# A change to a kernel

A Trainium2 kernel in raw Bass. Each change is traced through the code before it is run; then its result is given, and at the end why.

## The inputs

The reference program's inputs, by name, type and shape:

~~~text
x: float32 [16, 56, 128]
ctx_1024: float32 [16, 1500, 128]
L0_attn_Wqk_t: float32 [128, 128]
L0_attn_Wv_t: float32 [128, 128]
L0_attn_Wo_t: float32 [128, 128]
L0_attn_tau_t: float32 [16, 1, 1]
L0_attn_Wqk_c: float32 [128, 128]
L0_attn_Wv_c: float32 [128, 128]
L0_attn_Wo_c: float32 [128, 128]
L0_attn_tau_c: float32 [8, 1, 1]
L0_attn_ln1_w: float32 [128]
L0_attn_ln1_b: float32 [128]
L0_attn_ln2_w: float32 [128]
L0_attn_ln2_b: float32 [128]
L0_attn_gamma1: float32 [128]
L0_attn_gamma2: float32 [128]
L0_xattn_wq: float32 [128, 128]
L0_xattn_bq: float32 [128]
L0_xattn_wk: float32 [128, 128]
L0_xattn_bk: float32 [128]
L0_xattn_wv: float32 [128, 128]
L0_xattn_bv: float32 [128]
L0_xattn_wo: float32 [128, 128]
L0_xattn_bo: float32 [128]
L0_ffn_gate_w: float32 [8, 128]
L0_ffn_wg: float32 [8, 512, 128]
L0_ffn_wu: float32 [8, 512, 128]
L0_ffn_wd: float32 [8, 128, 512]
~~~

## The kernel

This version passes the check below. Parts that the changes do not touch are left out, as marked.

~~~python
from contextlib import ExitStack
import numpy as np
import concourse.bass as bass
from concourse import mybir
F32 = mybir.dt.float32
F32R = mybir.dt.float32r
ALU = mybir.AluOpType
ACT = mybir.ActivationFunctionType
AX = mybir.AxisListType
B, N, D, S = 16, 56, 128, 1500
H, DH = 16, 8
CH, CD = 8, 16
E, I = 8, 512
EPS = 1e-5
PAIRS = B // 2
PITCH = 64
HQ = H * N
HALF = HQ // 2
# ... lines 19 to 28 left out
MATS = ["Wqk_t", "Wv_t", "Wo_t", "Wqk_c", "Wv_c", "Wo_c", "wq", "wk", "wv", "wo0", "wo1", "wo2", "wo3"]
ROWS = ["gamma1", "gamma2", "bv", "bo"]
COLS = ["ln1_w", "ln1_b", "ln2_w", "ln2_b", "bq", "bk", "tau_t", "tau_c"]
class Steps:
    def __init__(self, engine, sem):
        self.engine, self.sem, self.n = engine, sem, 0
    def mark(self, instruction):
        instruction.then_inc(self.sem, 1)
        self.n += 1
    def wait(self):
        self.engine.wait_ge(self.sem, self.n)
    def again(self, engine):
        self.engine = engine
        return self
def shape_constants():
# ... lines 44 to 47 left out
    quarter = (row[:, None] // DH % 4 == np.arange(4)[None, :]) * 1.0
    block = np.where(row[:, None] // CD == row[None, :] // CD, 0.0, OFF_BLOCK)
    before = np.broadcast_to((np.arange(E)[None, :] < np.arange(E)[:, None]) * 1.0, (128, E, E)).reshape(128, -1)
    parts = {"ident": ident, "den": den, "block": block,
             "ones": np.ones((128, 128)), "head": head, "quarter": quarter, "before": before}
# ... lines 53 to 58 left out
def build(nc, x_in, ctx_in, mats_in, rows_in, cols_in, gate_in, consts_in, const_at, wgu_in, wd_in, out):
    ctx = ExitStack()
    with ctx:
        def sb(name, shape, dt=F32):
            return ctx.enter_context(nc.sbuf_tensor(name, shape, dt))
        def sem(name):
            return ctx.enter_context(nc.semaphore(name))
        PS = ctx.enter_context(nc.psum_tensor("PS", [128, 8, 512], F32))
        X = sb("X", [128, PAIRS, D])
        mats = sb("mats", [128, len(MATS), D])
        rows = sb("rows", [128, len(ROWS), D])
        cols = sb("cols", [128, len(COLS)])
        gate = sb("gate", [128, E])
        consts = sb("consts", [128, consts_in.shape[1]])
        MAT = {n: mats[:, k, :] for k, n in enumerate(MATS)}
        ROW = {n: rows[:, k, :] for k, n in enumerate(ROWS)}
        COL = {n: cols[:, k:k + 1] for k, n in enumerate(COLS)}
        C = {n: consts[:, a:a + w] for n, (a, w) in const_at.items()}
# ... lines 77 to 82 stand in the diff
        x_loaded = sem("x_loaded")
        consts_loaded = sem("consts_loaded")
        weights_loaded = sem("weights_loaded")
        dve_steps = sem("dve_steps")
        moments_ready = sem("moments_ready")
# ... lines 88 to 94 stand in the diff
            step.wait()
# ... lines 96 to 112 stand in the diff
                body(2 * i + 1, 1, i)
                body(2 * i + 2, 0, i + 1)
            for n in range(count - 3, count):
                body(n, n % 2, n // 2)
        def exists(n, count):
            return not isinstance(n, int) or n < count
        def later(n, first):
            return not isinstance(n, int) or n >= first
        ctxT = sb("ctxT", [128, 2, S])
        k_full = sb("k_full", [128, S])
        k_hi = sb("k_hi", [128, 2, S], F32R)
        k_lo = sb("k_lo", [128, 2, S], F32R)
        max_turn = sb("max_turn", [128, 2, 128])
        values = sb("values", [KR, 2, KT, H // 2, 32])
# ... lines 127 to 143 left out
        def project_keys(pe, b, j, u, c, bank=MISC):
            if c == 0:
                pe.wait_ge(ctx_loaded[j], 16 * (u + 1))
            nc.tensor.matmul(bank[:, 0:KW], MAT["wk"], ctxT[:, j, KW * c:KW * c + KW], start=True, stop=True
                             ).then_inc(k_projected, 1)
        def project_values(pe, b, j, u, c, bank=MISC):
            if c == 0:
                pe.wait_ge(ctx_loaded[j], 16 * (u + 1))
            for t in range(4):
                k0 = KR * (4 * c + t)
                last = nc.tensor.matmul(bank[0:KR, 128 * t:128 * t + 128], ctxT[:, j, k0:k0 + KR], MAT["wv"],
# ... lines 155 to 161 left out
        def read_keys(act, b, j, u, c, bank=MISC):
# ... lines 163 to 165 left out
            k = slice(KW * c, KW * c + KW)
# ... lines 167 to 171 left out
        def split_keys(pool, b, j, u):
            if later(b, 2):
                pool.wait_ge(stack_loaded[j], 16 * STACK_DMAS * u)
            for c in range(KC):
                pool.wait_ge(k_ready, KC * b + c + 1)
                k = slice(KW * c, KW * c + KW)
                nc.gpsimd.tensor_tensor(k_lo[:, j, k], k_full[:, k], k_hi[:, j, k].bitcast(F32), ALU.subtract
                                        ).then_inc(k_lo_ready, 1)
        def read_values(dve, b, j, c, bank=MISC):
# ... lines 181 to 183 left out
            nc.vector.tensor_tensor(
                values[:, j, 4 * c:4 * c + 4, :, 0:2 * DH],
                bank[0:KR, :].rearrange("p (t g d) -> p t g d", t=4, g=H // 2),
                ROW["bv"][0:KR].rearrange("p (g d) -> p g d", g=H // 2).unsqueeze(1)
                .broadcast_to([KR, 4, H // 2, 2 * DH]), ALU.add).then_inc(v_ready, 1)
# ... lines 189 to 193 left out
        with s1:
            Z = sb1("Z", [128, PAIRS, D])
            Y = sb1("Y", [128, PAIRS, D])
            qkT = sb1("qkT", [128, PAIRS * 128])
            v_all = sb1("v_all", [N, B, D])
            coef = sb1("coef", [128, 3])
            scaled = sb1("scaled", [128, PAIRS * 128])
            squared = sb1("squared", [128, PAIRS * 128])
# ... lines 202 to 208 left out
            heads_out = sb1("heads_out", [128, 2, 2, 4 * PITCH])
            wo_quarter = sb1("wo_quarter", [128, 4, D])
            wo_scaled = sb1("wo_scaled", [128, 2, D])
            gram_left = sb1("gram_left", [128, B, D])
            gram_right = sb1("gram_right", [128, B, D])
            gram = sb1("gram", [128, B, D])
            gmin = sb1("gmin", [128, B])
            gsum = sb1("gsum", [128, B])
            z_ready = sem("z_ready")
            y_ready = sem("y_ready")
            y_turned = sem("y_turned")
# ... lines 220 to 225 stand in the diff
            v_all_ready = sem("v_all_ready")
            scaled_ready = sem("scaled_ready")
            blocks_dve = sem("blocks_dve")
            blocks_pool = sem("blocks_pool")
            logits_done = sem("logits_done")
            max_done = sem("max_done")
            shifted_ready = sem("shifted_ready")
            exp_ready = sem("exp_ready")
            sum_done = sem("sum_done")
            inverse_done = sem("inverse_done")
            probs_ready = sem("probs_ready")
# ... lines 237 to 258 left out
            def batch_block(src, p, e):
                v = src[:, :].rearrange("q (b n) -> q b n", n=PITCH)
# ... lines 261 to 263 left out
            QUARTER_MASK = C["quarter"].unsqueeze(2).broadcast_to([128, GH, N])
            with nc.Block() as block:
                @block.sync
                def _(sp):
                    sp.dma_start(X[:, :, :], x_in).then_inc(x_loaded, 16)
                    sp.dma_start(consts[:, :], consts_in).then_inc(consts_loaded, 16)
                    sp.dma_start(cols[:, :], cols_in).then_inc(consts_loaded, 16)
                    sp.dma_start(rows[:, :, :], rows_in).then_inc(consts_loaded, 16)
                    sp.dma_start(mats[:, :, :], mats_in).then_inc(weights_loaded, 16)
                    sp.dma_start(gate[:, :], gate_in).then_inc(weights_loaded, 16)
                    load_ctx(sp, 0, 0)
                    load_ctx(sp, 1, 1)
# ... lines 276 to 283 stand in the diff
                        if later(p, 2):
                            pool.wait_ge(logits_done, p - 1)
                        if later(p, 2):
                            for e in range(2):
                                nc.gpsimd.tensor_tensor(by_head(q_block[:, j, e, :]), batch_block(scaled, p, e),
                                                        QUARTER_MASK, ALU.mult)
                        for e in range(2):
                            last = nc.gpsimd.tensor_tensor(by_head(q_square[:, j, e, :]), batch_block(squared, p, e),
                                                           QUARTER_MASK, ALU.mult)
                        last.then_inc(blocks_pool, 1)
                    def scale_probs(p, j):
                        pool.wait_ge(inverse_done, p + 1)
                        tile = by_head(probs[:, p % PROBS, :])
                        nc.gpsimd.tensor_tensor(tile, tile, row_sum[:, j, :].unsqueeze(2).broadcast_to([128, H, N]), ALU.mult
                                                ).then_inc(probs_ready, 1)
                    for p in range(2):
# ... lines 300 to 305 stand in the diff
                        if p + 1 < PAIRS:
                            scale_probs(p + 1, (p + 1) % 2)
                    nc.gpsimd.memset(gram_left[:, :, :], -0.5).then_inc(left_filled, 1)
                    layernorm_power(pool, 2)
                    nc.gpsimd.memset(max_turn[:, :, :], 0.0)
                    split_keys(pool, 0, 0, 0)
# ... lines 312 to 317 stand in the diff
                        nc.scalar.activation(T[:, c * 512:(c + 1) * 512], PS[:, c, :], ACT.Identity,
                                             bias=COL["ln1_b"], scale=COL["ln1_w"]).then_inc(y_copied, 1)
                    for c in range(2):
                        act.wait_ge(qk_projected, c + 1)
                        nc.scalar.copy(qkT[:, c * 512:(c + 1) * 512], PS[:, 2 + c, :]).then_inc(qk_read, 1)
                    act.wait_ge(qk_read, 2)
# ... lines 324 to 335 stand in the diff
                            h0 = 8 * a + 4 * c
                            last = nc.scalar.copy(probsT[:, p % 2, h0:h0 + 4, :],
                                                  PS[0:N, 4 + c, :].rearrange("p (h n) -> p h n", h=4))
                        last.then_inc(turned_copied[a], 1)
                    def copy_heads(p):
                        act.wait_ge(pv1_done, p + 1)
                        nc.scalar.copy(heads_out[:, p % 2, :, :], HEADS.rearrange("p (e n) -> p e n", e=2)
                                       ).then_inc(pv1_copied, 1)
                    for p in range(PAIRS):
                        copy_turned(p, 0)
                        if p >= 1:
                            copy_heads(p - 1)
                        if p + 2 < PAIRS:
                            exp(p + 2)
                        copy_turned(p, 1)
                    copy_heads(PAIRS - 1)
                    for c in range(KC):
                        read_keys(act, 0, 0, 0, c)
                    for c in range(2):
                        act.wait_ge(y_turned, c + 3)
                        once = PS[:, c, :].rearrange("p (b n) -> p b n", n=PITCH).unsqueeze(2)
                        nc.scalar.activation(T2[:, 8 * c:8 * c + 8, :, :], once.broadcast_to([128, B // 2, 2, PITCH]),
                                             ACT.Identity, bias=COL["ln2_b"], scale=COL["ln2_w"]).then_inc(y_copied, 1)
                    for c in range(4):
                        act.wait_ge(qkc_projected, c + 1)
                        r = slice(PITCH, 2 * PITCH)
# ... lines 362 to 364 left out
                    for c in range(2):
                        act.wait_ge(vc_projected, c + 1)
                        nc.scalar.copy(qkT[:, c * 512:(c + 1) * 512], PS[:, 6 + c, :]).then_inc(vc_ready, 1)
                    for c in range(2):
                        act.wait_ge(gram_shift, c + 1)
                        for g in range(8 * c, 8 * c + 8):
                            last = nc.scalar.activation(gram[:, g, :], gram[:, g, :], ACT.Exp, bias=gmin[:, g:g + 1],
                                                        scale=-1.0, accum_out=gsum[:, g:g + 1])
                        last.then_inc(gram_exp, 1)
                    for c in range(2):
                        act.wait_ge(mixed, c + 1)
                        nc.scalar.copy(gram[:, 8 * c:8 * c + 8, :],
                                       PS[:, 2 * c:2 * c + 2, :].rearrange("p a (b d) -> p (a b) d", b=4)
                                       ).then_inc(mixed_copied, 1)
                @block.vector
                def _(dve):
# ... lines 381 to 399 stand in the diff
                                                           QUARTER_MASK, ALU.mult)
                        last.then_inc(blocks_dve, 1)
                    def by_group(tile):
                        return tile.rearrange("p (g h) -> p g h", g=GROUPS)
                    def shift(p, j):
                        dve.wait_ge(logits_done, p + 1)
                        logits = PS[:, 0:GROUPS, 0:GW].rearrange("p g (h n) -> p g h n", h=GH)
                        nc.vector.tensor_reduce(out=by_group(row_max[:, j, :]), in_=logits, axis=AX.X, op=ALU.max
                                                ).then_inc(max_done, 1)
                        dve.wait_ge(max_done, p + 1)
                        if p >= PROBS:
                            dve.wait_ge(turned, 4 * (p - PROBS + 1))
                        nc.vector.tensor_tensor(
                            probs[:, p % PROBS, :].rearrange("p (g h n) -> p g h n", g=GROUPS, h=GH), logits,
                            by_group(row_max[:, j, :]).unsqueeze(3).broadcast_to([128, GROUPS, GH, N]), ALU.subtract
                            ).then_inc(shifted_ready, 1)
                    def normalise(p, j):
                        dve.wait_ge(exp_ready, p + 1)
                        tile = by_head(probs[:, p % PROBS, :])
                        nc.vector.tensor_reduce(out=row_sum[:, j, :], in_=tile, axis=AX.X, op=ALU.add).then_inc(sum_done, 1)
                        dve.wait_ge(sum_done, p + 1)
                        nc.vector.reciprocal(row_sum[:, j, :], row_sum[:, j, :]).then_inc(inverse_done, 1)
# ... lines 422 to 439 stand in the diff
                                                ).then_inc(out1_added, 1)
                    for p in range(PAIRS):
                        if p + 1 < PAIRS:
                            normalise(p + 1, (p + 1) % 2)
                        if p >= 2:
# ... lines 445 to 450 stand in the diff
                    layernorm(dve, step, 2, Z, Y, y_ready)
                    step.mark(nc.vector.tensor_tensor(X[:, :, :], X[:, :, :], Z[:, :, :], ALU.add))
                    dve.wait_ge(left_filled, 1)
                    step.mark(nc.vector.memset(gram_left[PITCH // 2:PITCH, :, :], 0.0))
                    step.wait()
                    for c in range(4):
                        dve.wait_ge(qkc_projected, c + 1)
                        for side, r in ((gram_right, PITCH), (gram_left, N)):
                            last = nc.vector.tensor_copy(side[0:r, 4 * c:4 * c + 4, :],
                                                         PS[0:r, 2 + c, :].rearrange("p (b d) -> p b d", b=4))
                        last.then_inc(upper_ready, 1)
                    mask = C["block"].unsqueeze(1).broadcast_to([128, 8, D])
                    for c in range(2):
                        part = gram[:, 8 * c:8 * c + 8, :]
                        dve.wait_ge(gram_done, c + 1)
                        step.mark(nc.vector.scalar_tensor_tensor(
                            part, PS[:, 2 * c:2 * c + 2, :].rearrange("p a (b d) -> p (a b) d", b=4), coef[:, 2:3], mask,
                            ALU.mult, ALU.add))
                        step.wait()
                        nc.vector.tensor_reduce(out=gmin[:, 8 * c:8 * c + 8], in_=part, axis=AX.X, op=ALU.min
                                                ).then_inc(gram_shift, 1)
                    for c in range(2):
                        part, total = gram[:, 8 * c:8 * c + 8, :], gsum[:, 8 * c:8 * c + 8]
                        dve.wait_ge(gram_exp, c + 1)
                        step.mark(nc.vector.reciprocal(total, total))
                        step.wait()
                        nc.vector.tensor_tensor(part, part, total.unsqueeze(2).broadcast_to([128, 8, D]), ALU.mult
# ... lines 478 to 481 left out
                    for c in range(2):
                        dve.wait_ge(outc_done, c + 1)
                        nc.vector.tensor_tensor(X[:, 4 * c:4 * c + 4, :], X[:, 4 * c:4 * c + 4, :],
                                                PS[:, 4 + c, :].rearrange("p (b d) -> p b d", b=4), ALU.add
# ... lines 486 to 488 left out
                @block.tensor
                def _(pe):
                    def turn_tokens(number):
                        for c in range(2):
                            pe.wait_ge(y_ready, 2 * number + c + 1)
                            for p in range(4):
                                last = nc.tensor.transpose(PS[:, c, 128 * p:128 * p + 128], Y[:, 4 * c + p, :], C["ident"])
                            last.then_inc(y_turned, 1)
                    pe.wait_ge(consts_loaded, 48)
                    turn_tokens(0)
                    pe.wait_ge(weights_loaded, 32)
                    for c in range(2):
# ... lines 501 to 507 stand in the diff
                            mm.then_inc(v1_projected, 1)
                    def logit_products(p, j):
                        if not later(p, 2):
                            pe.wait_ge(blocks_dve, p + 1)
                        pe.wait_ge(blocks_pool, p + 1)
                        if later(p, 1):
                            pe.wait_ge(shifted_ready, p)
                        for g in range(GROUPS):
                            r = slice(32 * g, 32 * g + 32)
                            for e in range(2):
                                rows_ = slice(PITCH * e, PITCH * e + PITCH)
                                tokens = slice(128 * p + PITCH * e, 128 * p + PITCH * e + PITCH)
                                nc.tensor.matmul(PS[rows_, g, 0:GW], qkT[r, tokens],
                                                 q_block[r, j, e, :], start=True, stop=False)
                    def logit_squares(p, j):
                        for g in range(GROUPS):
                            r = slice(32 * g, 32 * g + 32)
                            for e in range(2):
                                last = nc.tensor.matmul(PS[PITCH * e:PITCH * e + PITCH, g, 0:GW],
                                                        C["ones"][r, 0:PITCH], q_square[r, j, e, :], start=False, stop=True)
                        last.then_inc(logits_done, 1)
                    def turn_probs(p, a):
# ... lines 530 to 535 left out
                        for h in range(8):
                            last = nc.tensor.transpose(PS[0:N, 4 + h // 4, 128 * (h % 4):128 * (h % 4) + 128],
                                                       probs[:, p % PROBS, (8 * a + h) * N:(8 * a + h + 1) * N], C["ident"])
                            if h % 4 == 3:
                                last.then_inc(turned, 1)
                    def attend(p):
                        pe.wait_ge(turned_copied[1], p + 1)
                        if p >= 1:
                            pe.wait_ge(pv1_copied, p)
                        for e in range(2):
                            for k in range(4):
                                last = nc.tensor.matmul(
                                    PS[32 * k:32 * k + 32, 6, 256 * e:256 * e + 256], v_all[:, 2 * p + e, 32 * k:32 * k + 32],
                                    probsT[:, p % 2, 4 * k:4 * k + 4, PITCH * e:PITCH * e + PITCH], start=True, stop=True)
# ... lines 550 to 556 stand in the diff
                                last = nc.tensor.matmul(PS[PITCH * e:PITCH * e + PITCH, 7, 0:D],
                                                        heads_out[:, p % 2, e, PITCH * k:PITCH * k + PITCH],
                                                        wo_quarter[:, k, :], start=(k == 0), stop=(k == 3))
                        last.then_inc(out1_done, 1)
# ... lines 561 to 568 stand in the diff
                            logit_squares(p + 2, p % 2)
                        turn_probs(p, 0)
                        if p >= 1:
                            attend(p - 1)
                        turn_probs(p, 1)
                        if p >= 1:
                            project_heads(p - 1)
                    attend(PAIRS - 1)
                    project_heads(PAIRS - 1)
                    pe.wait_ge(out1_added, PAIRS)
                    first_keys(pe, 0)
                    turn_tokens(1)
                    pe.wait_ge(y_copied, 4)
                    for b in range(B):
                        twice = T2[:, b, :, :].rearrange("p a n -> p (a n)")
                        mm = nc.tensor.matmul(PS[:, 2 + b // 4, 128 * (b % 4):128 * (b % 4) + 128], twice, MAT["Wqk_c"],
# ... lines 585 to 588 left out
                    for c in range(2):
                        nc.tensor.matmul(PS[:, 6 + c, :], MAT["Wv_c"], T2[:, 8 * c:8 * c + 8, 0, :], start=True, stop=True
                                         ).then_inc(vc_projected, 1)
                    for b in range(B):
                        if b % 4 == 0:
                            pe.wait_ge(squares_ready, b // 4 + 1)
                            pe.wait_ge(upper_ready, b // 4 + 1)
                        r = slice(0, PITCH + N)
                        mm = nc.tensor.matmul(PS[:, b // 4, 128 * (b % 4):128 * (b % 4) + 128], gram_left[r, b, :],
                                              gram_right[r, b, :], start=True, stop=True)
                        if b % 8 == 7:
                            mm.then_inc(gram_done, 1)
# ... lines 601 to 606 stand in the diff
                            last = nc.tensor.matmul(PS[:, g // 4, 128 * (g % 4):128 * (g % 4) + 128], gram[:, g, :],
                                                    wo_scaled[:, 1, :], start=True, stop=True)
                        last.then_inc(mixed, 1)
                    pe.wait_ge(mixed_copied, 2)
                    pe.wait_ge(vc_ready, 2)
                    for c in range(2):
                        for p in range(4 * c, 4 * c + 4):
                            for e in range(2):
                                last = nc.tensor.matmul(
                                    PS[PITCH * e:PITCH * e + PITCH, 4 + c, 128 * (p % 4):128 * (p % 4) + 128],
                                    qkT[:, 128 * p + PITCH * e:128 * p + PITCH * e + PITCH], gram[:, 2 * p + e, :],
# ... lines 618 to 621 left out
        w_gate_up = sb("w_gate_up", [128, 2, 2 * I])
        w_down = sb("w_down", [128, 2, IT, D])
# ... lines 624 to 634 left out
        with s2:
# ... lines 636 to 641 left out
            HALF_TILES = [slice(0, -(-HALF // 128)), slice(-(-HALF // 128), QT7)]
# ... lines 643 to 676 left out
            Y2 = q_all[:, :].rearrange("p (a d) -> p a d", a=PAIRS)
# ... lines 678 to 714 left out
            with nc.Block() as block:
                @block.sync
                def _(sp):
                    def load_stack(b, j):
# ... lines 719 to 722 left out
                        for q, part in enumerate((k_hi, k_lo, k_hi)):
                            for g in range(GROUPS):
                                sp.dma_start(k_stack[32 * q:32 * q + 32, j, g, :].bitcast(F32),
                                             part[32 * g:32 * g + 32, j, :].bitcast(F32)).then_inc(stack_loaded[j], 16)
                    def load_copies():
                        sp.wait_ge(q_split, 2)
                        for q, part in enumerate((q_hi[:, :].bitcast(F32), q_hi[:, :].bitcast(F32), q_all[:, :])):
                            for g in range(GROUPS):
                                sp.dma_start(q_copies[32 * q:32 * q + 32, g, :, :].bitcast(F32),
                                             part[32 * g:32 * g + 32].rearrange("p (b n) -> p b n", n=PITCH)
# ... lines 733 to 763 left out
                def _(pool):
                    nc.gpsimd.memset(ones_row, 1.0).then_inc(ones_ready, 1)
                    layernorm_power(pool, 3)
                    split_keys(pool, 1, 1, 0)
                    def blocks(b, j):
                        q = q_hi[:, :].bitcast(F32).rearrange("p (b n) -> p b n", n=PITCH)[:, bass.ds(b, 1), 0:N]
                        nc.gpsimd.tensor_tensor(q_block_hi[:, j, :].rearrange("p (h n) -> p h n", h=H),
                                                q.broadcast_to([128, H, N]),
                                                C["head"].unsqueeze(2).broadcast_to([128, H, N]), ALU.mult
                                                ).then_inc(q_blocks, 1)
                    def stack_queries(b, j):
                        lay = [SHIFT_ROW, GROUPS, GH, N]
                        own = C["quarter"][0:SHIFT_ROW, :].unsqueeze(1).unsqueeze(3).broadcast_to(lay)
                        nc.gpsimd.tensor_tensor(
                            q_stack[0:SHIFT_ROW, j, :].rearrange("p (g h n) -> p g h n", g=GROUPS, h=GH),
                            q_copies[:, :, bass.ds(b, 1), :].bitcast(F32).broadcast_to(lay), own, ALU.mult
# ... lines 780 to 796 left out
                def _(act):
                    for c in range(KC):
                        read_keys(act, 1, 1, 0, c)
                    for c in range(2):
                        act.wait_ge(y2_turned, c + 1)
                        nc.scalar.copy(T[:, c * 512:(c + 1) * 512], PS[:, c, :]).then_inc(y2_copied, 1)
                    def negate_rows(b, j, u, a):
# ... lines 804 to 806 left out
                        r = slice(0, HALF_TILES[a].stop - HALF_TILES[a].start)
                        nc.scalar.mul(neg_rows[r, j, a, :], turn_bank(b, a)[r, 0:128], -1.0).then_inc(rows_ready, 1)
                    def exps(b, t):
# ... lines 810 to 812 left out
                        nc.scalar.activation(P[:, t % RING, :].rearrange("p (a n) -> p a n", a=2),
                                             PS[0:KR, 2 * (t % 2):2 * (t % 2) + 2, 0:HALF], ACT.Exp).then_inc(p_ready, 1)
                    def copy_sums(b):
                        act.wait_ge(pv_done, KT * (b + 1))
                        act.wait_ge(o_scaled, b + 1)
                        nc.scalar.copy(heads_sum[:, :], OSUM).then_inc(o_copied, 1)
# ... lines 819 to 833 left out
                def _(dve):
                    step = steps_of["dve"].again(dve)
                    layernorm(dve, step, 3, X, Y2, y2_ready)
                    dve.wait_ge(y2_ready, 2)
                    nc.vector.tensor_tensor(X[:, :, :], X[:, :, :], ROW["bo"].unsqueeze(1).broadcast_to([128, PAIRS, D]),
                                            ALU.add).then_inc(o_scaled, 1)
                    projected = PS[:, 2:4, :].rearrange("p a n -> p (a n)")
                    for c, part in enumerate((slice(0, 2 * PITCH), slice(2 * PITCH, B * PITCH))):
                        dve.wait_ge(q_projected, c + 1)
                        step.mark(nc.vector.tensor_scalar(q_all[:, part], projected[:, part], COL["bq"], DH ** -0.5,
                                                          ALU.add, ALU.mult))
                        step.wait()
                        step.mark(nc.vector.tensor_copy(q_hi[:, part], q_all[:, part]))
                        step.wait()
                        nc.vector.tensor_tensor(q_all[:, part], q_all[:, part], q_hi[:, part].bitcast(F32), ALU.subtract
                                                ).then_inc(q_split, 1)
                    def take_max(b, j, n):
                        dve.wait_ge(max_scored, QT7 * KC * b + n + 1)
                        nc.vector.tensor_reduce(out=chunk_max[:, n // KC, n % KC:n % KC + 1],
                                                in_=PS[:, max_bank(b, n), 0:KW], axis=AX.X, op=ALU.max
                                                ).then_inc(max_taken, 1)
                    def join_max(b, a):
# ... lines 856 to 859 left out
                        nc.vector.tensor_reduce(out=max_turn[:, a, 0:tiles.stop - tiles.start], in_=chunk_max[:, tiles, :],
                                                axis=AX.X, op=ALU.max).then_inc(max_ready, 1)
# ... lines 862 to 867 left out
                    def invert(b, a):
                        half = slice(2 * N * a, 2 * N * a + 2 * N)
                        dve.wait_ge(den_done, b + 1)
                        nc.vector.reciprocal(heads_out2[:, half], DEN[:, half]).then_inc(den_inverted, 1)
                    def scale_heads(b):
                        dve.wait_ge(den_inverted, 2 * b + 2)
                        nc.vector.tensor_tensor(heads_out2[:, :], heads_out2[:, :], heads_sum[:, :], ALU.mult
                                                ).then_inc(o_scaled, 1)
                    def residual(b, j, u):
                        dve.wait_ge(out_done, b + 1)
                        r = slice(PITCH * j, PITCH * j + N)
                        nc.vector.tensor_tensor(X[r, bass.ds(u, 1), :], X[r, bass.ds(u, 1), :],
                                                OUT2[r, :].unsqueeze(1), ALU.add).then_inc(x2_ready, 1)
# ... lines 881 to 905 left out
                    residual(B - 1, 1, PAIRS - 1)
                @block.tensor
                def _(pe):
                    pe.wait_ge(v_ready, KC)
                    first_keys(pe, 1)
                    for c in range(2):
                        pe.wait_ge(y2_ready, c + 1)
                        for p in range(4):
                            last = nc.tensor.transpose(PS[:, c, 128 * p:128 * p + 128], Y2[:, 4 * c + p, :], C["ident"])
                        last.then_inc(y2_turned, 1)
                    for c in range(2):
                        pe.wait_ge(y2_copied, c + 1)
                        nc.tensor.matmul(PS[:, 2 + c, :], MAT["wq"], T[:, c * 512:(c + 1) * 512], start=True, stop=True
# ... lines 919 to 938 left out
                    def turn_max(b, a):
# ... lines 940 to 944 left out
                        nc.tensor.transpose(turn_bank(b, a)[:, 0:128], max_turn[:, a, :], C["ident"]).then_inc(max_turned, 1)
# ... lines 946 to 975 left out
                    def denominators(b):
                        pe.wait_ge(o_copied, b + 1)
                        nc.tensor.matmul(DEN, C["den"], heads_sum[:, :], start=True, stop=True
                                         ).then_inc(den_done, 1)
                    def project_out(b, j):
                        pe.wait_ge(o_scaled, b + 2)
                        take_bank(BANK_OF["out", 0], (x2_ready, b + 1))
                        for n in range(4):
                            last = nc.tensor.matmul(OUT2[PITCH * j:PITCH * j + N, :], heads_out2[:, N * n:N * n + N],
                                                    MAT[f"wo{n}"], start=(n == 0), stop=(n == 3))
# ... lines 986 to 1044 left out
        with s3:
            UNITS = 2 * IT
            Y3 = sb3("Y3", [128, PAIRS, D])
# ... lines 1048 to 1098 left out
            with nc.Block() as block:
                @block.sync
                def _(sp):
                    sp.wait_ge(y3_ready, 2)
                    for b, n, tile, row, size in moves:
                        r0 = PITCH * (b % 2) + n
                        sp.dma_start(X3[row:row + size, tile, :], X[r0:r0 + size, b // 2, :]).then_inc(moved, 16)
# ... lines 1106 to 1119 left out
                def _(pool):
                    def split(e, j):
                        pool.wait_ge(w_rounded, e + 1)
                        nc.gpsimd.tensor_tensor(w_lo[:, j, :], w_gate_up[:, j, :], w_hi[:, j, :].bitcast(F32), ALU.subtract
                                                ).then_inc(w_split, 1)
                    layernorm_power(pool, 4)
# ... lines 1126 to 1131 left out
                def _(act):
                    def round_weights(e, j, u):
# ... lines 1134 to 1136 left out
                        nc.scalar.copy(w_hi[:, j, :], w_gate_up[:, j, :]).then_inc(w_rounded, 1)
                    act.wait_ge(x2_ready, B)
                    round_weights(0, 0, 0)
                    for c in range(2):
                        act.wait_ge(y3_turned, c + 1)
                        rows_, part = slice(c * HALF, (c + 1) * HALF), PS[:, c, :].rearrange("p (b n) -> p b n", n=PITCH)
                        for dst in (T_hi, T3):
                            last = nc.scalar.copy(dst[:, rows_].rearrange("p (b n) -> p b n", n=N), part[:, :, 0:N])
                        last.then_inc(y3_copied, 1)
                    def period(e, j, u):
                        for k in range(UNITS):
# ... lines 1148 to 1152 left out
                            if k == 3 and isinstance(e, int) and e == 0:
                                act.wait_ge(route_shifted, 1)
                                nc.scalar.activation(weight[:, :, :], weight[:, :, :], ACT.Exp).then_inc(route_exp, 1)
# ... lines 1156 to 1159 left out
                def _(dve):
                    step = steps_of["dve"].again(dve)
                    dve.wait_ge(x2_ready, B)
                    layernorm(dve, step, 4, X, Y3, y3_ready)
                    dve.wait_ge(y3_copied, 2)
                    for c in range(2):
                        part = slice(c * HALF, (c + 1) * HALF)
                        nc.vector.tensor_tensor(T_lo[:, part], T3[:, part], T_hi[:, part].bitcast(F32), ALU.subtract
                                                ).then_inc(*((summed, FREE_BANKS) if c == 0 else (t_split, 1)))
                    def route(k):
                        all_pairs = [128, TT, E, E]
                        if k == 0:
                            dve.wait_ge(routed, 1)
                            step.mark(nc.vector.tensor_copy(logit[:, :, :],
                                                            PS[:, 7, 0:TT * E].rearrange("p (a e) -> p a e", e=E)))
                            step.wait()
                            nc.vector.tensor_reduce(out=best[:, :], in_=logit[:, :, :], axis=AX.X, op=ALU.max)
# ... lines 1177 to 1179 left out
                            step.mark(nc.vector.tensor_tensor(ties[:, :, :, :], other, own, ALU.is_equal))
                        if k == 1:
                            step.wait()
                            nc.vector.tensor_tensor(weight[:, :, :], logit[:, :, :],
                                                    best[:, :].unsqueeze(2).broadcast_to([128, TT, E]), ALU.subtract
                                                    ).then_inc(route_shifted, 1)
                            before = C["before"].rearrange("p (e f) -> p e f", e=E).unsqueeze(1).broadcast_to(all_pairs)
                            step.mark(nc.vector.tensor_tensor(ties[:, :, :, :], ties[:, :, :, :], before, ALU.mult))
                        if k == 2:
                            step.wait()
                            step.mark(nc.vector.tensor_tensor(beats[:, :, :, :], beats[:, :, :, :], ties[:, :, :, :], ALU.add))
                        if k == 3:
                            step.wait()
                            step.mark(nc.vector.tensor_reduce(out=rank[:, :, :], in_=beats[:, :, :, :], axis=AX.X, op=ALU.add))
                        if k == 5:
                            step.wait()
                            dve.wait_ge(route_exp, 1)
                            step.mark(nc.vector.scalar_tensor_tensor(weight[:, :, :], rank[:, :, :], 2.0, weight[:, :, :],
                                                                     ALU.is_lt, ALU.mult))
                            step.wait()
                            step.mark(nc.vector.tensor_reduce(out=weight_sum[:, :], in_=weight[:, :, :], axis=AX.X, op=ALU.add))
                        if k == 6:
                            step.wait()
                            step.mark(nc.vector.reciprocal(weight_sum[:, :], weight_sum[:, :]))
                        if k == 7:
                            step.wait()
                            step.mark(nc.vector.tensor_tensor(weight[:, :, :], weight[:, :, :],
                                                              weight_sum[:, :].unsqueeze(2).broadcast_to([128, TT, E]), ALU.mult))
                            step.wait()
                            dve.wait_ge(moved, 16 * len(moves))
                    def add_outputs(e, j, half):
# ... lines 1211 to 1217 left out
                        for p in half_tiles(half):
                            last = nc.vector.scalar_tensor_tensor(
                                X3[:, p, :], PS[:, 4 + 2 * j + half, 128 * (p % 4):128 * (p % 4) + 128],
                                weight_now[:, j, p:p + 1], X3[:, p, :], ALU.mult, ALU.add)
                        last.then_inc(summed, 1)
                    def period(e, j, u):
                        for k in range(UNITS):
# ... lines 1225 to 1227 left out
                            nc.vector.tensor_tensor(
                                hidden[:, j, t, c * HALF:(c + 1) * HALF], gated[:, k % 2, :], PS[:, 2 + k % 2, 0:HALF],
                                ALU.mult).then_inc(hidden_ready, 1)
# ... lines 1231 to 1238 left out
                def _(pe):
                    for c in range(2):
                        pe.wait_ge(y3_ready, c + 1)
                        for p in range(4):
                            last = nc.tensor.transpose(PS[:, c, 128 * p:128 * p + 128], Y3[:, 4 * c + p, :], C["ident"])
# ... lines 1244 to 1265 left out
                    def period(e, j, u):
                        down_turn[0] = u if j == 1 else u - 1
                        pe.wait_ge(w_split, e + 1)
                        for k in range(UNITS):
# ... lines 1270 to 1272 left out
                            for side, done in ((0, gate_done), (1, up_done)):
                                w = slice(I * side + 128 * t, I * side + 128 * t + 128)
                                bank = PS[:, 2 * side + k % 2, 0:HALF]
                                hi, lo = (part[:, c * HALF:(c + 1) * HALF] for part in (T_hi, T_lo))
# ... lines 1277 to 1285 left out
def lay_out(a):
    a = {k: np.asarray(v) for k, v in a.items()}
    f = np.float32
    x = np.zeros((128, PAIRS, D), f)
    for e in range(2):
        x[PITCH * e:PITCH * e + N] = a["x"][e::2].transpose(1, 0, 2)
    wo_t = a["L0_xattn_wo"].T.reshape(2, 4, 2, DH, D)
# ... lines 1293 to 1297 left out
    mats = [a["L0_attn_" + n] for n in MATS[:6]] + [a["L0_xattn_" + n].T for n in MATS[6:9]] + list(wo)
# ... lines 1299 to 1306 left out
    return {"x_in": x, "ctx_in": np.ascontiguousarray(a["ctx_1024"].transpose(0, 2, 1)), "mats_in": mats, "rows_in": rows,
            "cols_in": np.ascontiguousarray(cols), "gate_in": np.ascontiguousarray(a["L0_ffn_gate_w"].T),
# ... lines 1309 to 1321 left out
~~~

## The check

Each version is built for the chip and then run in the instruction-level simulator with its race detector on. The run must end, and the outputs must be finite and agree with the reference within bounds. A version can fail by a data race, a semaphore race, a deadlock, NaN or inf, wrong values, a read of memory that it has not written, or a refusal by the build. The simulator fills memory that was never written with NaN and refuses most reads of bytes that still belong to an earlier tile. The race detector takes semaphore waits and drains, with what follows from them, as order. Queue order serves between TensorE's matmuls and transposes, except in the row-tile case below; on another engine it does not order a compute instruction's write after an earlier compute instruction's read, whatever the distance. It also counts as data races, when nothing orders them, two engines on one PSUM bank and 32-partition quadrant, reads included; two matmuls from different row tiles of one tiling mode into one bank and quadrant; and two Pool instructions in which different Q7 cores both read or both write the same 16 partitions, the cores being counted from each operand's start partition. A wait on an engine's compute instruction covers its earlier compute instructions. Most reads of SBUF or PSUM bytes last written under another tensor's name are refused, padding included.

## Change 1, to the kernel above

~~~diff
--- before.py
+++ after.py
@@ -77,6 +77,7 @@
         stats = sb("stats", [128, PAIRS, 6])
         moments = sb("moments", [128, PAIRS, 2])
         rstd = sb("rstd", [128, PAIRS])
+        rstd_once = sb("rstd_once", [128, PAIRS])
         minus_half = sb("minus_half", [128, PAIRS])
         T = sb("T", [128, PAIRS * 128])
         Tb = T[:, :].rearrange("p (b n) -> p b n", n=PITCH)
@@ -88,7 +89,13 @@
         eps_added = sem("eps_added")
         rstd_ready = sem("rstd_ready")
         steps_of = {}
-        def layernorm(dve, step, number, src, dst, ready):
+        def normed(dst, src, scale, ready):
+            for p in range(PAIRS):
+                last = nc.vector.tensor_scalar(dst[:, p, :], src[:, p, :], moments[:, p, 0:1], scale[:, p:p + 1],
+                                               ALU.subtract, ALU.mult)
+                if p % (PAIRS // 2) == PAIRS // 2 - 1:
+                    last.then_inc(ready, 1)
+        def take_moments(step, src):
             for p in range(PAIRS):
                 last = nc.vector.bn_stats(out=stats[:, p, :], in_=src[:, p, :])
             step.mark(last)
@@ -96,17 +103,17 @@
             for p in range(PAIRS):
                 last = nc.vector.bn_aggr(out=moments[:, p, :], in_=stats[:, p, :])
             last.then_inc(moments_ready, 1)
+        def layernorm(dve, step, number, src, dst, ready):
+            take_moments(step, src)
             dve.wait_ge(rstd_ready, number + 1)
-            for p in range(PAIRS):
-                last = nc.vector.tensor_scalar(dst[:, p, :], src[:, p, :], moments[:, p, 0:1], rstd[:, p:p + 1],
-                                               ALU.subtract, ALU.mult)
-                if p % (PAIRS // 2) == PAIRS // 2 - 1:
-                    last.then_inc(ready, 1)
+            normed(dst, src, rstd, ready)
+        def power(pool, number, dst, factor, added):
+            nc.gpsimd.tensor_scalar(dst[:, :], moments[:, :, 1], factor, added, ALU.mult, ALU.add).then_inc(eps_added, 1)
+            pool.wait_ge(eps_added, number + 2)
+            nc.gpsimd.tensor_tensor(dst[:, :], dst[:, :], minus_half[:, :], ALU.pow).then_inc(rstd_ready, 1)
         def layernorm_power(pool, number):
-            pool.wait_ge(moments_ready, number + 1)
-            nc.gpsimd.tensor_scalar(rstd[:, :], moments[:, :, 1], EPS, None, ALU.add).then_inc(eps_added, 1)
-            pool.wait_ge(eps_added, number + 2)
-            nc.gpsimd.tensor_tensor(rstd[:, :], rstd[:, :], minus_half[:, :], ALU.pow).then_inc(rstd_ready, 1)
+            pool.wait_ge(moments_ready, number)
+            power(pool, number, rstd, 1.0, EPS)
         def pipelined(engine, body, count):
             body(0, 0, 0)
             with engine.Fori(0, (count - 4) // 2) as i:
@@ -220,6 +227,7 @@
             y_copied = sem("y_copied")
             coef_ready = sem("coef_ready")
             wo_ready = sem("wo_ready")
+            wo_scaled_ready = sem("wo_scaled_ready")
             qk_projected = sem("qk_projected")
             qk_read = sem("qk_read")
             v1_projected = sem("v1_projected")
@@ -276,8 +284,9 @@
                 @block.gpsimd
                 def _(pool):
                     nc.gpsimd.memset(minus_half[:, :], -0.5).then_inc(eps_added, 1)
-                    layernorm_power(pool, 0)
-                    layernorm_power(pool, 1)
+                    pool.wait_ge(moments_ready, 1)
+                    power(pool, 0, rstd, 1.0 + EPS, EPS * EPS)
+                    power(pool, 1, rstd_once, 1.0, EPS)
                     pool.wait_ge(consts_loaded, 48)
                     pool.wait_ge(scaled_ready, 1)
                     def blocks(p, j):
@@ -300,6 +309,7 @@
                         blocks(p, p)
                     blocks(2, 0)
                     scale_probs(0, 0)
+                    pool.wait_ge(scaled_ready, 2)
                     for p in range(PAIRS):
                         if p + 3 < PAIRS:
                             blocks(p + 3, (p + 1) % 2)
@@ -312,6 +322,8 @@
                     nc.gpsimd.memset(values[:, :, :, :, :], 1.0).then_inc(cleared, 1)
                 @block.scalar
                 def _(act):
+                    act.wait_ge(eps_added, 1)
+                    nc.scalar.activation(gsum[:, 0:1], minus_half[:, 0:1], ACT.Exp)
                     act.wait_ge(consts_loaded, 48)
                     for c in range(2):
                         act.wait_ge(y_turned, c + 1)
@@ -324,12 +336,17 @@
                     def exp(p):
                         act.wait_ge(shifted_ready, p + 1)
                         nc.scalar.activation(probs[:, p % PROBS, :], probs[:, p % PROBS, :], ACT.Exp).then_inc(exp_ready, 1)
-                    for c in range(4):
-                        act.wait_ge(v1_projected, c + 1)
-                        nc.scalar.copy(v_all[:, 4 * c:4 * c + 4, :],
-                                       PS[0:N, 4 + c, :].rearrange("p (b d) -> p b d", b=4)).then_inc(v_all_ready, 1)
                     for p in range(2):
+                        for c in range(2 * p, 2 * p + 2):
+                            act.wait_ge(v1_projected, c + 1)
+                            nc.scalar.copy(v_all[:, 4 * c:4 * c + 4, :],
+                                           PS[0:N, 4 + c, :].rearrange("p (b d) -> p b d", b=4)).then_inc(v_all_ready, 1)
                         exp(p)
+                    act.wait_ge(wo_scaled_ready, 1)
+                    for k in range(4):
+                        last = nc.scalar.activation(wo_quarter[:, k, :], wo_scaled[:, 0, :], ACT.Copy,
+                                                    scale=C["quarter"][:, k:k + 1])
+                    last.then_inc(wo_ready, 1)
                     def copy_turned(p, a):
                         for c in range(2):
                             act.wait_ge(turned, 4 * p + 2 * a + c + 1)
@@ -381,19 +398,25 @@
                     step = Steps(dve, dve_steps)
                     steps_of["dve"] = step
                     dve.wait_ge(x_loaded, 16)
-                    layernorm(dve, step, 0, X, Z, z_ready)
-                    dve.wait_ge(z_ready, 2)
-                    layernorm(dve, step, 1, Z, Y, y_ready)
+                    take_moments(step, X)
+                    dve.wait_ge(rstd_ready, 1)
+                    normed(Y, X, rstd, y_ready)
+                    dve.wait_ge(rstd_ready, 2)
+                    normed(Z, X, rstd_once, z_ready)
                     dve.wait_ge(consts_loaded, 48)
                     nc.vector.tensor_scalar(coef[:, 0:1], COL["tau_t"], 2.0 / DH ** 0.5, None, ALU.mult)
                     nc.vector.tensor_scalar(coef[:, 1:2], COL["tau_t"], -1.0 / DH ** 0.5, None, ALU.mult)
                     nc.vector.tensor_scalar(coef[:, 2:3], COL["tau_c"], -2.0 / N ** 0.5, None, ALU.mult
                                             ).then_inc(coef_ready, 1)
                     dve.wait_ge(coef_ready, 1)
-                    dve.wait_ge(qk_read, 2)
-                    nc.vector.tensor_scalar(scaled[:, :], qkT[:, :], coef[:, 0:1], None, ALU.mult)
-                    nc.vector.scalar_tensor_tensor(squared[:, :], qkT[:, :], coef[:, 1:2], qkT[:, :], ALU.mult, ALU.mult
-                                                   ).then_inc(scaled_ready, 1)
+                    def scale_tokens(c):
+                        part = slice(c * 512, (c + 1) * 512)
+                        dve.wait_ge(qk_read, c + 1)
+                        nc.vector.scalar_tensor_tensor(squared[:, part], qkT[:, part], coef[:, 1:2], qkT[:, part],
+                                                       ALU.mult, ALU.mult)
+                        nc.vector.tensor_scalar(scaled[:, part], qkT[:, part], coef[:, 0:1], None, ALU.mult
+                                                ).then_inc(scaled_ready, 1)
+                    scale_tokens(0)
                     def blocks(p, j):
                         for e in range(2):
                             last = nc.vector.tensor_tensor(by_head(q_block[:, j, e, :]), batch_block(scaled, p, e),
@@ -422,18 +445,14 @@
                     dve.wait_ge(scaled_ready, 1)
                     for p in range(2):
                         blocks(p, p)
-                        if p == 1:
-                            dve.wait_ge(weights_loaded, 32)
-                            nc.vector.tensor_tensor(wo_scaled[:, 0, :], MAT["Wo_t"], ROW["gamma1"], ALU.mult)
-                            step.mark(nc.vector.tensor_tensor(wo_scaled[:, 1, :], MAT["Wo_c"], ROW["gamma2"], ALU.mult))
-                            step.wait()
-                            for k in range(4):
-                                last = nc.vector.tensor_scalar(wo_quarter[:, k, :], wo_scaled[:, 0, :],
-                                                               C["quarter"][:, k:k + 1], None, ALU.mult)
-                            last.then_inc(wo_ready, 1)
                     shift(0, 0)
+                    scale_tokens(1)
                     shift(1, 1)
+                    dve.wait_ge(weights_loaded, 32)
+                    nc.vector.tensor_tensor(wo_scaled[:, 0, :], MAT["Wo_t"], ROW["gamma1"], ALU.mult
+                                            ).then_inc(wo_scaled_ready, 1)
                     normalise(0, 0)
+                    dve.wait_ge(z_ready, 2)
                     def add_heads(p):
                         dve.wait_ge(out1_done, p + 1)
                         nc.vector.tensor_tensor(Z[:, p, :], Z[:, p, :], OUT1, ALU.add
@@ -445,6 +464,9 @@
                             add_heads(p - 2)
                         if p + 2 < PAIRS:
                             shift(p + 2, p % 2)
+                        if p + 2 == PAIRS:
+                            nc.vector.tensor_tensor(wo_scaled[:, 1, :], MAT["Wo_c"], ROW["gamma2"], ALU.mult
+                                                    ).then_inc(wo_scaled_ready, 1)
                     for p in range(PAIRS - 2, PAIRS):
                         add_heads(p)
                     dve.wait_ge(out1_added, PAIRS)
@@ -501,7 +523,7 @@
                         pe.wait_ge(y_copied, c + 1)
                         nc.tensor.matmul(PS[:, 2 + c, :], MAT["Wqk_t"], T[:, c * 512:(c + 1) * 512], start=True, stop=True
                                          ).then_inc(qk_projected, 1)
-                    for b in range(B):
+                    def project_tokens(b):
                         mm = nc.tensor.matmul(PS[0:N, 4 + b // 4, 128 * (b % 4):128 * (b % 4) + 128], Tb[:, b, 0:N],
                                               MAT["Wv_t"], start=True, stop=True)
                         if b % 4 == 3:
@@ -550,7 +572,9 @@
                         last.then_inc(pv1_done, 1)
                     def project_heads(p):
                         pe.wait_ge(pv1_copied, p + 1)
-                        if p >= 1:
+                        if p == 0:
+                            pe.wait_ge(wo_ready, 1)
+                        else:
                             pe.wait_ge(out1_added, p)
                         for k in range(4):
                             for e in range(2):
@@ -561,8 +585,9 @@
                     for p in range(2):
                         logit_products(p, p)
                         logit_squares(p, p)
+                        for b in range(8 * p, 8 * p + 8):
+                            project_tokens(b)
                     pe.wait_ge(v_all_ready, 4)
-                    pe.wait_ge(wo_ready, 1)
                     for p in range(PAIRS):
                         if p + 2 < PAIRS:
                             logit_products(p + 2, p % 2)
@@ -601,6 +626,7 @@
                     pe.wait_ge(vc_ready, 2)
                     for c in range(2):
                         project_values(pe, 0, 0, 0, c, (SPARE, MISC)[c])
+                    pe.wait_ge(wo_scaled_ready, 2)
                     for c in range(2):
                         pe.wait_ge(gram_ready, c + 1)
                         for g in range(8 * c, 8 * c + 8):
~~~

### Trace

1. Hunks in order.
- New SBUF buffer `rstd_once` [128, 8].
- `normed` and `take_moments` are split out of `layernorm`. `power(pool, number, dst, factor, added)` is new, and `layernorm_power` now waits `moments_ready >= number`.
- New semaphore `wo_scaled_ready`.
- Pool: two `power` calls after one `moments_ready` wait, and a `scaled_ready >= 2` wait after `scale_probs(0, 0)`.
- ACT: a dummy Exp into `gsum[:, 0:1]`, the `v_all` copies interleaved with `exp`, and `wo_quarter` now made on ACT.
- DVE: Y and Z both come straight from X, `scale_tokens(c)` works by halves, the `wo_scaled` halves move, and the `z_ready` wait moves.
- PE: `project_tokens` goes between logits, on banks 4-7. The `wo_ready` wait moves to `project_heads(0)`, and `wo_scaled_ready >= 2` stands before the mixing.

2. Is the fused normalisation the same function? With v the variance of X, Z = (x-m)/sqrt(v+EPS), whose mean is 0 and variance v/(v+EPS). Y then is (x-m)/sqrt(v + EPS(v+EPS)) = (x-m)/sqrt(v(1+EPS)+EPS²). `power(pool, 0, rstd, 1.0 + EPS, EPS * EPS)` gives exactly that. Zero padding rows get (1e-10)^-0.5 = 1e5 times 0, which is finite.

3. Semaphore counts for the moments. `moments_ready` is 1 after X and 2 after layernorm 2, where `layernorm_power(pool, 2)` waits for 2; numbers 3 and 4 follow the same way. `eps_added` is 1 from the memset, then 2 and 3 from the two powers, against waits `number + 2` = 2 and 3. `rstd_ready` reaches 1 and 2, and number 2 waits for 3. The counts agree.

4. Can `rstd` or `moments` be overwritten too early? DVE first rewrites `moments` in layernorm 2. By then it has passed `dve.wait_ge(rstd_ready, 2)`, which covers Pool's reads, and `dve.wait_ge(z_ready, 2)`, which covers its own `normed` reads. Pool rewrites `rstd` only after `moments_ready` 2, a later DVE instruction than the reads. `rstd_once` is written by power 1 and read after `rstd_ready` 2.

5. The dummy Exp reads `minus_half[:, 0:1]` after `eps_added >= 1`, which the memset supplies first on the Pool queue. It writes exp(-0.5) to `gsum[:, 0:1]`, which is rewritten by `accum_out` much later, behind waits on other engines whose work follows later ACT copies. Both operands are SBUF, and the result is finite.

6. `scale_tokens(0)`: `dve.wait_ge(qk_read, c + 1)` is `qk_read >= 1`, columns 0-511, thus pairs 0-3. DVE blocks need only pairs 0 and 1, and Pool's first calls pairs 0-2. Pool's next is p = 3, then 4..7 after `scaled_ready` 2. The last, p = 7, uses columns 896-1023, in the second half. The SBUF data in `qkT`, `scaled` and `squared` is therefore present when read. For p = 4 the PE read of `qkT[r, 512:...]` is covered by `blocks_pool` 5, behind `scaled_ready` 2 and so `qk_read` 2.

7. The old wait `dve.wait_ge(qk_read, 2)` before the scaling also protected something else: the PSUM banks. Which banks do the reads and the next writes use? ACT runs `nc.scalar.copy(qkT[:, c * 512:(c + 1) * 512], PS[:, 2 + c, :])`, so c = 0 reads bank 2 and c = 1 reads bank 3. `logit_products(0, 0)` writes `PS[rows_, g, 0:GW]` for g in `range(GROUPS)`. The definition of GROUPS is left out, but r = 32g slices 128 partitions, `turn_probs` uses banks 4 and 5, and `quarter` has four heads per group out of H = 16, so GROUPS is 4 and g = 3 is bank 3.

8. What does PE wait for before that write? For p = 0 the waits are `blocks_dve >= 1` and `blocks_pool >= 1`; `later(0, 1)` is false, so no `shifted_ready`. `blocks_dve` 1 follows DVE `scaled_ready >= 1`, which follows `scale_tokens(0)`, which follows `qk_read >= 1`. `blocks_pool` 1 follows `consts_loaded` 48 and `scaled_ready >= 1`. PE's own earlier wait is `y_copied` 2, which precedes both qk copies on ACT. None of these implies `qk_read` 2.

9. Could another path order ACT's bank 3 read? The second `qk_read` increment is awaited by `scale_tokens(1)` on DVE, placed after `shift(0, 0)`, and by ACT itself. `shift(0, 0)` in turn waits for `logits_done` 1, after the PE writes. `project_tokens` carries no wait and now comes after the p = 0 logits. So the ACT read of bank 3, all 128 partitions, and the PE matmul into bank 3 have no order between them. The write also replaces bytes that the copy still has to read. The Trainium skill's PSUM page says PE write against a ScalarE read in one bank and quadrant collides and must be semaphore-guarded by bank. DVE's `shift(0, 0)` read of banks 0-3 against the same ACT copy is unordered too. Banks 0, 1 and 2 are safe, as their copies come no later than `qk_read` 1.

10. Remaining places. Deadlock: ACT does v copies 0 and 1, exp(0), copies 2 and 3, exp(1). PE logits(1) wait for `shifted_ready` 1 from `shift(0, 0)`, which needs only logits(0), then tokens 8-15 feed copies 2 and 3. `wo_scaled_ready` 1 comes after `shift(1, 1)`, and normalise(0) needs exp(0) only. No cycle appears.

11. `wo_quarter` on ACT reads `wo_scaled[:, 0, :]` after `wo_scaled_ready` 1 and a [128,1] scale from `consts`, loaded by `consts_loaded` 48. PE reads it after `wo_ready` 1 at p = 0. `wo_scaled[:, 1, :]` is written at p = 6 and PE waits for 2. `add_heads` reads Z after `z_ready` 2. These close.

12. Weighing: normalisation, counts and moved weights hold, and no deadlock appears. The fault is the weakened `qk_read` guard: PE's group 3 logits for pair 0 go into bank 3 while ACT's second qk copy from bank 3 is unordered with them. In time the copy likely finishes first, so the values may be right, but the detector goes by order. The forecast is a data race on PSUM bank 3.

Verdict before the run: it fails with a data race (chance of passing: 5 in 100).

### Result

The version failed with a data race.

~~~text
PsumBankConflict: PSUM bank conflict (core 0): PE WRITE(PS) and the earlier Activation READ(PS) both use PSUM bank 3, partitions 0-31, and nothing orders them: the earlier instruction is Activation instruction #5 and engine PE is only synchronized with Activation instructions through #4.
Prior Instruction I-148 : ACT TensorCopy wait:S[qk_projected]>=2 out=[dt.float32@qkT_set+512:[[1024, 128], [1, 512]]] in=[dt.float32@PS_set+1536:[[4096, 128], [1, 512]]]  update:S[qk_read]++1
Current Instruction I-546 :  PE Matmult out=[dt.float32@PS_set+1536:[[4096, 64], [1, 224]]] in=[dt.float32@q_block_set+86016:[[896, 32], [1, 224]], dt.float32@qkT_set+98304:[[1024, 32], [1, 64]]] start_tensor_calc=True stop_tensor_calc=False tile_size=(32, 64) tile_position=(96, 0) 
~~~

## Trying a fix

Step 9 found this: PE instruction I-546 writes bank 3 unordered with ACT's second copy I-148, because DVE now scales after `qk_read` 1. PE itself must wait for `qk_read` 2 before pair 0's logits; that keeps DVE's halves and orders the `shift(0, 0)` read too.

~~~diff
--- before.py
+++ after.py
@@ -583,4 +583,5 @@
                                                         wo_quarter[:, k, :], start=(k == 0), stop=(k == 3))
                         last.then_inc(out1_done, 1)
+                    pe.wait_ge(qk_read, 2)
                     for p in range(2):
                         logit_products(p, p)
~~~

`qk_read` 2 comes from ACT's second qk copy, so the read of bank 3 is complete before any logit matmul, and `logits_done` carries that order to DVE. No deadlock follows: the copy needs only `qk_projected` 2, which PE issued earlier. No count changes. The remaining risk is a second fault hidden behind the first, in the moved `wo_quarter` work or the dummy Exp; steps 5, 10 and 11 close on recount. Chance of passing: 88 in 100.

The patched version passed the check.

The run confirms that the added wait removes the reported conflict and that nothing behind it fails the check; the patched version was not run on a chip. It cures the race but adds more order than needed: group 3 alone uses bank 3, yet groups 0 to 2 of pair 0 wait too. "PE itself must wait" is too strong: a wait for `qk_read` 2 on DVE before `blocks_dve` 1 also serves. A wait on PE just before g = 3 of pair 0 in `logit_products` also serves, and leaves the product matmuls of groups 0 to 2 out of it.

## Why change 1 failed

The Trainium skill's PSUM page gives the ground: a TensorE write and a ScalarE read on one bank and quadrant are to be guarded by a semaphore, or, when they overlap, they raise an error and spoil data; the check counts them as a data race when nothing orders them. Before the change, `dve.wait_ge(qk_read, 2)` ahead of `scaled_ready` gave PE that order through `blocks_dve`. On a chip the fault does harm if the two overlap; nothing forbids that, and no chip run is shown.

The trace in hindsight. The forecast of a data race on PSUM bank 3 was right. Steps 7 to 9 decided it, and they hold: `qk_read >= 1` was followed through `scaled_ready` and the block semaphores to PE, and the bank 3 read was found outside it. Step 7 inferred GROUPS = 4 because its definition is left out; the message's bank and `tile_position=(96, 0)` fit g = 3. Step 9's DVE read in `shift(0, 0)` was not reported; the patch orders it through `logits_done`. The failing run stops at the conflict, so it tests only the early part of what steps 2 to 6 say, and not what steps 10 and 11 say. The patched version keeps those lines and passed, which agrees with them.

To carry over. When a change splits one wait for two copies into a wait per half, check what else the full count guarded: here it also freed the PSUM bank that a later matmul overwrites, though the half's SBUF data was ready.
